# A change to a kernel

A Trainium2 kernel in Tile for eight cores. Each change is traced through the code before it is run; then its result is given, and at the end why.

## The inputs

The reference program's inputs, by name, type and shape, before any split over the cores:

~~~text
L0_attn_a_x: bfloat16 [2, 2048, 256]
L0_attn_a_w_qkv: bfloat16 [256, 768]
L0_attn_a_w_out: bfloat16 [256, 256]
L0_attn_a_pos_bias: bfloat16 [44, 16]
L0_attn_a_scale_embed: bfloat16 [44, 16]
L0_attn_a_if_gain: bfloat16 [16]
L0_attn_b_Wqkv: bfloat16 [256, 768]
L0_attn_b_Wo: bfloat16 [256, 256]
L0_ffn_W1: bfloat16 [8, 1024, 256]
L0_ffn_b1: bfloat16 [8, 1024]
L0_ffn_W2: bfloat16 [8, 256, 1024]
L0_ffn_b2: bfloat16 [8, 256]
~~~

## The kernel

This version passes the check below.

~~~python
import numpy as np
import ml_dtypes
import concourse.bass as bass
from concourse import mybir
BF = mybir.dt.bfloat16
F32 = mybir.dt.float32
AF = mybir.ActivationFunctionType
ALU = mybir.AluOpType
GROUP = [list(range(8))]
DIAG = [128, 96, 384]
EPS = 1e-5
LO, HI = 1e-26, 1e26
def input_shard_spec():
    w = ("core_a", "core_b", "hbm")
    return {
        "L0_ffn_W1": (w, None, None),
        "L0_ffn_b1": (w, None),
        "L0_ffn_W2": (w, None, None),
        "L0_ffn_b2": (w, None),
    }
def _consts():
    p = np.arange(128)
    c = {}
    c["ident"] = np.eye(128)
    e = np.arange(16)
    c["hmask"] = np.concatenate([p[:, None] // 16 + 8 * ct == e[None, :] for ct in range(2)], 1).astype(float)
    gs = np.zeros((128, 128))
    gm = np.zeros((128, 2))
    for h in range(16):
        gs[h, p // 16 == h % 8] = 1.0
        gm[h, h // 8] = 1.0
    c["gsel"] = gs
    c["gmask"] = gm
    return c
BANKS = [[0, 1, 2], [3, 4, 10], [5, 6, 7], [8, 9]]
def _rope():
    inv = 1.0 / 10000.0 ** (np.arange(0, 16, 2, dtype=np.float32) / 16)
    fr = np.outer(np.arange(2048, dtype=np.float32), inv)
    emb = np.concatenate([fr, fr], -1)
    e = np.arange(128) % 16
    tab = np.stack([np.cos(emb).T[e], np.sin(emb).T[e]], 1)
    return tab.reshape(128, 2, 4, 512).transpose(2, 0, 1, 3)
def kernel(tc, ins, outs):
    nc = tc.nc
    bf = ml_dtypes.bfloat16
    cdict = _consts()
    offs, n = {}, 0
    for k, v in cdict.items():
        offs[k] = (n, n + v.shape[1])
        n += v.shape[1]
    cb_dram = nc.inline_tensor(np.concatenate(list(cdict.values()), 1).astype(bf), name="cbf")
    rope_dram = nc.inline_tensor(_rope().astype(bf), name="crope")
    indc = np.zeros((11, 4, 3))
    for b, gs in enumerate(BANKS):
        for u, g in enumerate(gs):
            indc[g, b, u] = 1.0
    ind_dram = nc.inline_tensor(indc.astype(bf), name="cind")
    fl = np.ones((8, 128, 2), np.float32)
    for r in (0, 4):
        fl[r, :, 0] = 0.0
        fl[r, :96, 1] = 0.0
    flag_dram = nc.inline_tensor(fl, name="cflag")
    deltas = list(range(41)) + DIAG
    tt = np.arange(512).reshape(4, 128).T
    neg_dram = nc.inline_tensor(np.where(tt[:, :, None] < np.array(deltas), -1e30, 0.0).astype(np.float32), name="cneg")
    x_d = ins["L0_attn_a_x"].rearrange("b t c -> (b t) c")
    out_d = outs[0].rearrange("b t c -> (b t) c")
    pid = nc.sync.partition_id()
    pidv = nc.vector.partition_id()
    with tc.sbuf_pool(name="per", bufs=1) as per, tc.sbuf_pool(name="wk", bufs=2) as wk, \
            tc.psum_pool(name="psm", bufs=1) as psm, \
            tc.tile_pool(name="dr", bufs=1, space=bass.MemoryType.DRAM) as dr:
        cnt = [0]
        state = {"mm": [6, 7, 0, 1], "i": 0}
        def bank(b, shape, dt=F32):
            cnt[0] += 1
            return psm.tile(shape, dt, name=f"ps{cnt[0]}", offset=2048 * b)
        def mm(shape, dt=F32):
            l = state["mm"]
            state["i"] += 1
            return bank(l[state["i"] % len(l)], shape, dt)
        def AP(t, dims):
            return bass.AP(tensor=t.tensor, offset=t.offset, ap=[list(t.ap[0])] + dims)
        xb = per.tile([128, 7, 256], BF, name="xb")
        hs = nc.s_assert_within((pid * 512 + 3712) & 4095, 0, 3712,
                                skip_runtime_bounds_check_because="a multiple of 512 plus 128, modulo 4096, is at most 3712")
        nc.sync.dma_start(out=xb[:, 0:3, :], in_=x_d[bass.ds(hs, 384), :].rearrange("(n p) c -> p n c", p=128))
        x_own = x_d[bass.ds(pid * 512, 512), :].rearrange("(n p) c -> p n c", p=128)
        nc.sync.dma_start(out=xb[:, 3:4, :], in_=x_own[:, 0:1, :])
        nc.sync.dma_start(out=xb[:, 4:7, :], in_=x_own[:, 1:4, :])
        flg = per.tile([128, 2], F32, name="flg")
        nc.sync.dma_start(out=flg[:], in_=flag_dram[bass.ds(pid, 1), :, :].rearrange("o p c -> (o p) c"))
        cb = per.tile([128, n], BF, name="cb")
        nc.scalar.dma_start(out=cb[:], in_=cb_dram[:, :])
        wa = per.tile([128, 2, 768], BF, name="wa")
        nc.scalar.dma_start(out=wa[:], in_=ins["L0_attn_a_w_qkv"].rearrange("(k p) n -> p k n", p=128))
        sem_in = per.tile([44, 16], BF, name="sem_in")
        nc.scalar.dma_start(out=sem_in[:], in_=ins["L0_attn_a_scale_embed"][:, :])
        warm = per.tile([1, 1], F32, name="warm")
        nc.vector.memset(warm[:], 0.0)
        nc.scalar.activation(warm[:], warm[:], AF.Exp)
        pbx = per.tile([11, 4, 32], BF, name="pbx")
        nc.vector.memset(pbx[:], 0.0)
        pb_d = ins["L0_attn_a_pos_bias"]
        for par in range(2):
            nc.sync.dma_start(out=pbx[5 * par:5 * par + 5, :, 0:16], in_=pb_d[0:40, :].rearrange("(g j u) h -> u g j h", g=5, u=2)[par])
        nc.sync.dma_start(out=pbx[10:11, :, 0:16], in_=pb_d[40:44, :].rearrange("(o j) h -> o j h", o=1))
        ind = per.tile([11, 4, 3], BF, name="ind")
        nc.sync.dma_start(out=ind[:], in_=ind_dram[:, :, :])
        gain = per.tile([16, 1], BF, name="gain")
        nc.sync.dma_start(out=gain[:], in_=ins["L0_attn_a_if_gain"].rearrange("(a b) -> a b", b=1))
        z = wk.tile([128, 2688], BF, name="Ph", bufs=3)
        nc.gpsimd.memset(z[:], 0.0)
        Dm = [dr.tile([128, 2688], BF, name=f"Dm{i}") for i in range(4)]
        Dh = dr.tile([40, 1280], BF, name="Dh")
        nc.sync.dma_start(out=Dh[:, :], in_=z[0:40, 0:1280])
        nc.sync.dma_start(out=Dm[0][:, :], in_=z[:])
        w12 = wk.tile([128, 2, 2048], BF, name="every")
        w1 = w12[:, 0, :].rearrange("p (a b) -> p a b", a=8)
        w2 = w12[:, 1, :].rearrange("p (a b) -> p a b", a=2)
        nc.sync.dma_start(out=w1, in_=ins["L0_ffn_W1"].rearrange("g (k p) n -> p (g k) n", p=128))
        nc.sync.dma_start(out=w2, in_=ins["L0_ffn_W2"].rearrange("g (k p) n -> p (g k) n", p=128))
        wo_raw = per.tile([128, 2, 256], BF, name="wo_raw")
        nc.sync.dma_start(out=wo_raw[:], in_=ins["L0_attn_a_w_out"].rearrange("(k p) n -> p k n", p=128))
        b1n = per.tile([8, 128], BF, name="b1n")
        nc.sync.dma_start(out=b1n[:], in_=ins["L0_ffn_b1"].rearrange("g (k p) -> (g k) p", p=128))
        b2 = per.tile([1, 256], BF, name="b2")
        nc.sync.dma_start(out=b2[:], in_=ins["L0_ffn_b2"][:, :])
        wbq = per.tile([128, 2, 768], BF, name="wbq")
        nc.sync.dma_start(out=wbq[:], in_=ins["L0_attn_b_Wqkv"].rearrange("(k p) n -> p k n", p=128))
        tabs = per.tile([128, 2, 512], BF, name="tabs")
        nc.sync.dma_start(out=tabs[:], in_=rope_dram[bass.ds(pid & 3, 1), :, :, :].rearrange("o p s t -> (o p) s t"))
        wob = per.tile([128, 2, 256], BF, name="wob")
        nc.sync.dma_start(out=wob[:], in_=ins["L0_attn_b_Wo"].rearrange("(k p) n -> p k n", p=128))
        for i in range(1, 4):
            nc.sync.dma_start(out=Dm[i][:, :], in_=z[:])
        def C(k):
            return cb[:, offs[k][0]:offs[k][1]]
        ident = C("ident")
        nhalf = per.tile([128, 8], F32, name="nhalf")
        nc.vector.memset(nhalf[:], -0.5)
        ones1 = per.tile([1, 168], BF, name="ones1")
        nc.vector.memset(ones1[:], 1.0)
        zrow = per.tile([1, 272], BF, name="zrow")
        nc.vector.memset(zrow[:], 0.0)
        onec = per.tile([128, 1], BF, name="onec")
        nc.vector.memset(onec[:], 1.0)
        kT = per.tile([128, 2, 896], BF, name="kT")
        qe = per.tile([128, 2, 600], BF, name="qe")
        qo = per.tile([128, 2, 600], BF, name="qo")
        for t_ in (qe, qo):
            nc.vector.memset(t_[:, :, 0:40], 0.0)
            nc.vector.memset(t_[:, :, 548:600], 0.0)
        VB = [per.tile([128, 4, 16, 17], BF, name=f"VB{c}") for c in range(4)]
        V = per.tile([128, 12, 16, 17], BF, name="V")
        nc.gpsimd.memset(V[:, :, :, 16:17], 1.0)
        for c in range(4):
            nc.gpsimd.memset(VB[c][:, :, :, 16:17], 1.0)
        recs = per.tile([128, 8, 16], F32, name="recs")
        hmf = per.tile([128, 8], F32, name="hmf")
        nc.gpsimd.tensor_copy(hmf[:], C("hmask")[:, 0:8])
        okt = per.tile([128, 8, 16], BF, name="okt")
        x2 = per.tile([128, 4, 256], F32, name="x2")
        M = per.tile([128, 2, 256], BF, name="M")
        bM = per.tile([1, 256], BF, name="bM")
        woa = per.tile([128, 2, 256], BF, name="woa")
        def ln_stats(xs, nb, nm):
            st = wk.tile([128, nb, 6], F32, name="st" + nm)
            mv = wk.tile([128, nb, 2], F32, name="mv" + nm)
            for b in range(nb):
                nc.vector.bn_stats(st[:, b, :], xs(b))
            for b in range(nb):
                nc.vector.bn_aggr(mv[:, b, :], st[:, b, :])
            ve = wk.tile([128, nb], F32, name="ve" + nm)
            nc.vector.tensor_scalar(ve[:], mv[:, :, 1], EPS, None, op0=ALU.add)
            return mv, ve
        def rstd(ve, nb, nm):
            rs = wk.tile([128, nb], F32, name="rs" + nm)
            nc.gpsimd.tensor_tensor(rs[:], ve[:], nhalf[:, 0:nb], op=ALU.pow)
            return rs
        def copy(act, dst, src):
            (nc.scalar.copy if act else nc.vector.tensor_copy)(dst, src)
        xT = per.tile([128, 2, 896], BF, name="xT")
        lnA = {}
        def stats_a(bl, nm):
            mv, ve = ln_stats(lambda b: xb[:, bl[b], :], len(bl), nm)
            rs = rstd(ve, len(bl), nm)
            for i, b in enumerate(bl):
                lnA[b] = (mv[:, i, 0:1], rs[:, i:i + 1])
        def norm_a(bl):
            tps = []
            for b, act in bl:
                xn = wk.tile([128, 256], BF, name="xna", bufs=4)
                nc.vector.tensor_scalar(xn[:], xb[:, b, :], *lnA[b], op0=ALU.subtract, op1=ALU.mult)
                tp = mm([128, 2, 128], BF)
                for k in range(2):
                    nc.tensor.transpose(tp[:, k, :], xn[:, 128 * k:128 * k + 128], ident)
                if act:
                    nc.scalar.copy(xT[:, :, 128 * b:128 * b + 128], tp[:])
                else:
                    tps.append((b, tp))
            for b, tp in tps:
                nc.vector.tensor_copy(xT[:, :, 128 * b:128 * b + 128], tp[:])
        def qproj(ct, a, b):
            ps = mm([128, 512])
            for k in range(2):
                nc.tensor.matmul(ps[:, 0:b - a], lhsT=wa[:, k, 128 * ct:128 * ct + 128], rhs=xT[:, k, 384 + a:384 + b], start=(k == 0), stop=(k == 1))
            copy(a > 0, qe[:, ct, 40 + a:40 + b], ps[:, 0:b - a])
            return lambda: nc.scalar.copy(qo[:, ct, 39 + a:39 + b], ps[:, 0:b - a])
        def kproj(ct, a, b, parts):
            ps = mm([128, 512])
            for k in range(2):
                nc.tensor.matmul(ps[:, 0:b - a], lhsT=wa[:, k, 256 + 128 * ct:384 + 128 * ct], rhs=xT[:, k, a:b], start=(k == 0), stop=(k == 1))
            return [lambda u=u, v=v: nc.scalar.copy(kT[:, ct, u:v], ps[:, u - a:v - a]) for (u, v) in parts]
        def vproj(b, act=True):
            a, nt = (128 * b, 128) if b < 7 else ((384 - 96 + 128 * (b - 7), 128) if b < 11 else (344, 40))
            ps = mm([128, 256])
            for k in range(2):
                nc.tensor.matmul(ps[0:nt, :], lhsT=xT[:, k, a:a + nt], rhs=wa[:, k, 512:768], start=(k == 0), stop=(k == 1))
            src = ps[0:nt, :].rearrange("p (h d) -> p h d", d=16)
            if b in (0, 1, 2, 7, 11):
                f = 1 if b == 7 else 0
                nc.scalar.activation(V[0:nt, b, :, 0:16], src, AF.Copy, scale=flg[0:nt, f:f + 1])
            else:
                copy(act, V[0:nt, b, :, 0:16], src)
        wse = per.tile([128, 2, 44, 16], BF, name="wse")
        def prep_wse():
            sprep = per.tile([44, 8, 16], BF, name="sprep")
            nc.gpsimd.tensor_copy(sprep[:], AP(sem_in[:], [[0, 8], [1, 16]]))
            seps = mm([128, 64])
            nc.tensor.matmul(seps[:, 0:44], lhsT=sprep[:].rearrange("p a b -> p (a b)"), rhs=ident[0:44, 0:44], start=True, stop=True)
            sew = per.tile([128, 44], F32, name="sew")
            def scale():
                nc.vector.tensor_scalar(sew[:], seps[:, 0:44], 1.0, 0.25, op0=ALU.add, op1=ALU.mult)
            def rest():
                for ct in range(2):
                    nc.gpsimd.tensor_tensor(wse[:, ct], AP(C("hmask")[:, 16 * ct:16 * ct + 16], [[0, 44], [1, 16]]), AP(sew[:], [[1, 44], [0, 16]]), op=ALU.mult)
                for b in (0, 1, 2, 7, 11):
                    f = 1 if b == 7 else 0
                    nc.gpsimd.tensor_scalar(V[:, b, :, 16], V[:, b, :, 16], flg[:, f:f + 1], None, op0=ALU.mult)
            return scale, rest
        def prep_ffn():
            w2T = wk.tile([128, 8, 256], BF, name="w2T", bufs=1)
            for o8 in range(8):
                tp = mm([128, 2, 128], BF)
                for k in range(2):
                    nc.tensor.transpose(tp[:, k, :], w2[:, k, 128 * o8:128 * o8 + 128], ident)
                nc.scalar.copy(w2T[:, o8, :].rearrange("p (a b) -> p a b", a=2), tp[:])
            b1p = mm([128, 8], BF)
            nc.tensor.transpose(b1p[:], b1n[:], ident[0:8, 0:8])
            b1T = per.tile([128, 8], BF, name="b1T")
            nc.scalar.copy(b1T[:], b1p[:])
            yield
            for k in range(2):
                ps = mm([128, 256])
                for o8 in range(8):
                    nc.tensor.matmul(ps[:], lhsT=w1[:, o8, 128 * k:128 * k + 128], rhs=w2T[:, o8, :], start=(o8 == 0), stop=(o8 == 7))
                nc.scalar.copy(M[:, k, :], ps[:])
                yield
            ps = mm([1, 256])
            for o8 in range(8):
                nc.tensor.matmul(ps[:], lhsT=b1T[:, o8:o8 + 1], rhs=w2T[:, o8, :], start=(o8 == 0), stop=False)
                if o8 == 3:
                    yield
            nc.tensor.matmul(ps[:], lhsT=ident[0:1, 0:1], rhs=b2[:], start=False, stop=True)
            nc.scalar.copy(bM[:], ps[:])
        def prep_woa():
            gps = mm([128, 2])
            nc.tensor.matmul(gps[:], lhsT=C("gsel")[0:16, :], rhs=grhs[:], start=True, stop=True)
            gv = per.tile([128, 2], F32, name="gv")
            nc.scalar.copy(gv[:], gps[:])
            for k in range(2):
                nc.scalar.activation(woa[:, k, :], wo_raw[:, k, :], AF.Copy, scale=gv[:, k:k + 1])
        bMb = per.tile([128, 256], F32, name="bMb")
        def prep_bmb():
            ps = mm([128, 256])
            nc.tensor.matmul(ps[:], lhsT=ones1[:, 0:128], rhs=bM[:], start=True, stop=True)
            nc.scalar.copy(bMb[:], ps[:])
        wrot = per.tile([128, 2, 2, 16, 16], BF, name="wrot")
        grhs = per.tile([16, 2], BF, name="grhs")
        def prep_gain():
            gf = per.tile([16, 1], F32, name="gf")
            nc.gpsimd.tensor_copy(gf[:], gain[:])
            nc.gpsimd.tensor_scalar(grhs[:], C("gmask")[0:16, :], gf[:, 0:1], None, op0=ALU.mult)
        def prep_wrot():
            for k in range(2):
                src = wbq[:, k, 0:512].rearrange("p (w h d) -> p w h d", d=16, w=2)
                nc.gpsimd.tensor_scalar(wrot[:, k, :, :, 0:8], src[:, :, :, 8:16], -1.0, None, op0=ALU.mult)
                nc.gpsimd.tensor_copy(wrot[:, k, :, :, 8:16], src[:, :, :, 0:8])
        Phs, prods, pts = {}, {}, {}
        Phh = per.tile([40, 80, 16], BF, name="Phh")
        def products(i, ct, fine=False):
            n0 = 168 if i == 0 else 128
            s_lo = -40 if i == 0 else 128 * i
            d = n0 - 128
            prod = wk.tile([128, 44, 168], BF, name="prod", bufs=3)
            prods[i, ct] = prod
            kd = kT[:, ct, 384 + 128 * i - 128:384 + 128 * i]
            qd = qe[:, ct, 40 + 128 * i:168 + 128 * i]
            if d:
                nc.gpsimd.memset(prod[:, 41:44, 0:d], 0.0)
            nc.gpsimd.tensor_tensor(prod[:, 41:43, d:n0], AP(qd, [[0, 2], [1, 128]]), AP(kd, [[32, 2], [1, 128]]), op=ALU.mult)
            nc.gpsimd.tensor_tensor(prod[:, 43, d:n0], qd, kT[:, ct, 128 * i:128 + 128 * i], op=ALU.mult)
            for par in range(2):
                ns = 21 - par
                qs = (qe, qo)[par][:, ct, s_lo + 40:s_lo + 40 + n0]
                kk = kT[:, ct, 384 + s_lo:384 + s_lo + n0]
                pieces = [(nc.vector, 0, 8), (nc.vector, 8, ns)]
                if ct == 1 and par == 1:
                    pieces = [(nc.gpsimd, 16, 20), (nc.vector, 0, 8), (nc.vector, 8, 16)]
                if fine:
                    pieces = [(e, j, min(j + 4, b_)) for (e, a_, b_) in pieces for j in range(a_, b_, 4)]
                for (eng, j0, j1) in pieces:
                    eng.tensor_tensor(prod[:, par + 2 * j0:par + 2 * j1 - 1:2, 0:n0],
                                      bass.AP(tensor=qs.tensor, offset=qs.offset + 2 * j0, ap=[list(qs.ap[0]), [2, j1 - j0], [1, n0]]),
                                      AP(kk, [[0, j1 - j0], [1, n0]]), op=ALU.mult)
                    if eng is nc.vector:
                        yield
        SLOTS = [[8 * g + 2 * j for j in range(4)] for g in range(5)] + [[8 * g + 2 * j + 1 for j in range(4)] for g in range(5)] + [[40, 41, 42, 43]]
        scs, pTs = {}, {}
        def scores(i, ct):
            n0 = 168 if i == 0 else 128
            if ct == 0:
                scs[i] = [bank(2 + b, [128, 3, 168]) for b in range(4)]
                pTs[i] = wk.tile([128, 11, 168], BF, name="pT", bufs=1)
                for b in range(4):
                    nc.tensor.matmul(scs[i][b][:, :, 0:n0], lhsT=pbx[:].rearrange("g a b -> g (a b)"), rhs=AP(ind[:, b, :], [[1, 3], [0, n0]]), start=True, stop=False, skip_group_check=True)
            for b, gs in enumerate(BANKS):
                for u, g in enumerate(gs):
                    for j, sl in enumerate(SLOTS[g]):
                        nc.tensor.matmul(scs[i][b][32 * j:32 * j + 16, u, 0:n0], lhsT=wse[:, ct, sl, :], rhs=prods[i, ct][:, sl, 0:n0],
                                         start=False, stop=(ct == 1), skip_group_check=True, tile_position=(0, 32 * j))
                if ct == 1:
                    for u, g in enumerate(gs):
                        if u == 0 and g != gs[-1] and gs[1] == g + 1:
                            m = 3 if gs[-1] == g + 2 else 2
                            nc.scalar.activation(pTs[i][:, g:g + m, 0:n0], scs[i][b][:, 0:m, 0:n0], AF.Exp)
                        elif g == 10:
                            nc.scalar.activation(pTs[i][:, g, 0:n0], scs[i][b][:, u, 0:n0], AF.Exp)
                if b == 1:
                    yield
        def scores_late(i):
            pTs[i] = wk.tile([128, 11, 168], BF, name="pT", bufs=1)
            for b, gs in enumerate(BANKS):
                sc = bank(5, [128, 3, 168])
                nc.tensor.matmul(sc[:, :, 0:128], lhsT=pbx[:].rearrange("g a b -> g (a b)"), rhs=AP(ind[:, b, :], [[1, 3], [0, 128]]), start=True, stop=False, skip_group_check=True)
                for ct in range(2):
                    for u, g in enumerate(gs):
                        for j, sl in enumerate(SLOTS[g]):
                            nc.tensor.matmul(sc[32 * j:32 * j + 16, u, 0:128], lhsT=wse[:, ct, sl, :], rhs=prods[i, ct][:, sl, 0:128],
                                             start=False, stop=(ct == 1), skip_group_check=True, tile_position=(0, 32 * j))
                    if ct == 0:
                        yield
                m = 2 if gs[-1] == 10 else len(gs)
                nc.scalar.activation(pTs[i][:, gs[0]:gs[0] + m, 0:128], sc[:, 0:m, 0:128], AF.Exp)
                if m < len(gs):
                    nc.scalar.activation(pTs[i][:, 10, 0:128], sc[:, m, 0:128], AF.Exp)
                yield
        def to_keys(i, bks=(0, 1), act=True):
            jobs = [("m", 40 if i == 0 else 0, 128, bks)]
            if i == 0:
                jobs.append(("h", 0, 40, (6, 7)))
            todo = []
            for (nm, lo, nt, bb) in jobs:
                pts[i, nm] = pt = wk.tile([nt, 704], BF, name="pt" + nm, bufs=2 if nm == "m" else 1)
                tp = [bank(b_, [128, 8, 4, 32], BF) for b_ in bb]
                for u, gs in enumerate(([0, 1, 2, 3, 4, 10], [5, 6, 7, 8, 9])):
                    for v, g in enumerate(gs):
                        nc.tensor.transpose(tp[u][0:nt, v].rearrange("p a b -> p (a b)"), pTs[i][:, g, lo:lo + nt], ident)
                copy(act, AP(pt[:], [[128, 5], [32, 4], [1, 16]]), tp[0][0:nt, 0:5, :, 0:16])
                copy(act, AP(pt[:, 640:704], [[16, 4], [1, 16]]), tp[0][0:nt, 5, :, 0:16])
                copy(act, AP(pt[:, 16:704], [[128, 5], [32, 4], [1, 16]]), tp[1][0:nt, 0:5, :, 0:16])
                hold = Phh
                if nm == "m":
                    hold = Phs[i] = wk.tile([128, 168, 16], BF, name="Ph", bufs=3)
                todo.append((Dm[i][:, :] if nm == "m" else Dh[:, :], 2688 if nm == "m" else 1280, pt, nt, hold))
            for (dram, pitch, pt, nt, hold) in todo:
                sk = bass.AP(tensor=dram.tensor, offset=dram.offset, ap=[[pitch + 16, nt], [1, 656]])
                nc.sync.dma_start(out=sk, in_=pt[0:nt, 0:656])
            for (dram, pitch, pt, nt, hold) in todo:
                nc.sync.dma_start(out=hold[:].rearrange("p t h -> p (t h)"), in_=dram)
        xg = per.tile([128, 4, 2, 128], BF, name="xg")
        def attn_out(src, wo, xres, xdst, nm, bk, act, ok=None):
            rec = recs[:, ok] if ok is not None else wk.tile([128, 16], F32, name="rec" + nm)[:]
            nc.vector.reciprocal(rec, src[:, :, 16])
            at = wk.tile([128, 16, 16], BF, name="at")
            nc.vector.tensor_tensor(at[:], src[:, :, 0:16], AP(rec, [[1, 16], [0, 16]]), op=ALU.mult)
            yield
            tp = bank(bk, [128, 2, 128], BF)
            for k in range(2):
                nc.tensor.transpose(tp[:, k, :], at[:, 8 * k:8 * k + 8, :].rearrange("p a b -> p (a b)"), ident)
            aT = wk.tile([128, 2, 128], BF, name="aT")
            copy(act and nm == "B", aT[:], tp[:])
            yield
            ps = bank(bk, [128, 256])
            for k in range(2):
                nc.tensor.matmul(ps[:], lhsT=aT[:, k, :], rhs=wo[:, k, :], start=(k == 0), stop=(k == 1))
            nc.vector.tensor_tensor(xdst, ps[:], xres, op=ALU.add)
        def ffn_blk(x, dst, nm, bk, act, lag=False, aside=None):
            mv, ve = ln_stats(lambda b: x, 1, nm)
            xc = wk.tile([128, 256], BF, name="xc")
            nc.vector.tensor_scalar(xc[:], x, mv[:, 0, 0:1], None, op0=ALU.subtract)
            rs = rstd(ve, 1, nm)
            if aside:
                aside()
            yield
            if lag:
                yield
            x1b = wk.tile([128, 256], F32, name="xb")
            nc.gpsimd.tensor_tensor(x1b[:], x, bMb[:], op=ALU.add)
            tp = bank(bk, [128, 2, 128], BF)
            for k in range(2):
                nc.tensor.transpose(tp[:, k, :], xc[:, 128 * k:128 * k + 128], ident)
            xT_ = wk.tile([128, 2, 128], BF, name="fT")
            copy(act, xT_[:], tp[:])
            yield
            ps = bank(bk, [128, 256])
            for k in range(2):
                nc.tensor.matmul(ps[:], lhsT=xT_[:, k, :], rhs=M[:, k, :], start=(k == 0), stop=(k == 1))
            nc.vector.scalar_tensor_tensor(out=dst, in0=ps[:], scalar=rs[:, 0:1], in1=x1b[:], op0=ALU.mult, op1=ALU.add)
        QM = per.tile([128, 4, 2, 8, 128], BF, name="QM")
        KT = [per.tile([128, 4, 2, 128], BF, name=f"KT{c}") for c in range(4)]
        acc = [per.tile([128, 16, 17], F32, name=f"acc{q}") for q in range(2)]
        accd = set()
        arrived = {}
        def gather(dst, src):
            with tc.collective(replica_groups=GROUP, shared_outs=[dst[:]], sems=1) as cc:
                (recv,) = cc.sems
                cc.remote_dma_broadcast_einops(dst[:], src, remote_sem=recv, repeat="R p f -> S p R f")
                cc.wait_inc(recv, 16, acquire=[dst[:]])
        roped = {}
        def rope_mm(c, w, bk):
            ps = bank(bk, [128, 2, 2, 128])
            for ct in range(2):
                if ct and c >= 2:
                    yield
                for k in range(2):
                    o_ = 256 * w + 128 * ct
                    nc.tensor.matmul(ps[:, 0, ct, :], lhsT=wbq[:, k, o_:o_ + 128], rhs=xg[:, c, k, :], start=(k == 0), stop=(k == 1))
                for k in range(2):
                    nc.tensor.matmul(ps[:, 1, ct, :], lhsT=wrot[:, k, w, 8 * ct:8 * ct + 8, :].rearrange("p a b -> p (a b)"),
                                     rhs=xg[:, c, k, :], start=(k == 0), stop=(k == 1))
            roped[c, w] = ps
        def rope_ew(c, ps, dst):
            m_ = wk.tile([128, 2, 2, 128], BF, name="ropem")
            for s in range(2):
                nc.vector.tensor_tensor(m_[:, s], ps[:, s], AP(tabs[:, s, 128 * c:128 * c + 128], [[0, 2], [1, 128]]), op=ALU.mult)
            nc.vector.tensor_tensor(dst, m_[:, 0], m_[:, 1], op=ALU.add)
        def chain(i):
            bk = 6 + i % 2
            Wd = wk.tile([128, 3, 16, 17], BF, name="Wd")
            for di in range(3):
                vb = {0: 2, 1: 7, 2: 0}[di] + i
                pp_ = pts[i, "m"][:, 656 + 16 * di:672 + 16 * di]
                nc.gpsimd.tensor_tensor(Wd[:, di], V[:, vb], AP(pp_, [[1, 16], [0, 17]]), op=ALU.mult)
            yield
            o = bank(bk, [128, 16, 17])
            of = o[:].rearrange("p h e -> p (h e)")
            for di in range(3):
                nc.tensor.matmul(of, lhsT=ident, rhs=Wd[:, di].rearrange("p h e -> p (h e)"), start=(di == 0), stop=False, skip_group_check=True)
            yield
            for h in range(16):
                if i == 0:
                    nc.tensor.matmul(o[0:40, h, :], lhsT=Phh[:, 40:80, h], rhs=V[0:40, 11, h, :], start=False, stop=False, skip_group_check=True)
                else:
                    nc.tensor.matmul(o[0:40, h, :], lhsT=Phs[i - 1][:, 128:168, h], rhs=V[:, 2 + i, h, :], start=False, stop=False, skip_group_check=True)
                    if h == 7 and i >= 2:
                        yield
            yield
            for h in range(16):
                nc.tensor.matmul(o[:, h, :], lhsT=Phs[i][:, 0:128, h], rhs=V[:, 3 + i, h, :], start=False, stop=(h == 15), skip_group_check=True)
                if h == 7 and i >= 2:
                    yield
            yield
            yield from post(i, o, i)
        def post(i, o, ok=None):
            bk = 6 + i % 2
            act = i <= 1
            yield from attn_out(o, woa, xb[:, 3 + i, :], x2[:, i, :], "A", bk, act, ok)
            yield from ffn_blk(x2[:, i, :], x2[:, i, :], "f", bk, act, i >= 2)
            mv, ve = ln_stats(lambda b: x2[:, i, :], 1, "g")
            rs = rstd(ve, 1, "g")
            yield
            if i >= 2:
                yield
                yield
            xn = wk.tile([128, 256], BF, name="xng")
            nc.vector.tensor_scalar(xn[:], x2[:, i, :], mv[:, 0, 0:1], rs[:, 0:1], op0=ALU.subtract, op1=ALU.mult)
            yield
            tp = bank(bk, [128, 2, 128], BF)
            for k in range(2):
                nc.tensor.transpose(tp[:, k, :], xn[:, 128 * k:128 * k + 128], ident)
            copy(act, xg[:, i], tp[:])
            yield
            kv = wk.tile([128, 512], BF, name="kv")
            every = wk.tile([128, 8, 512], BF, name="every")
            psv = bank(bk if i else 0, [128, 256])
            if i == 0:
                yield from rope_mm(i, 1, bk)
            for k in range(2):
                nc.tensor.matmul(psv[:], lhsT=xg[:, i, k, :], rhs=wbq[:, k, 512:768], start=(k == 0), stop=(k == 1))
            if i:
                copy(act, kv[:, 256:512], psv[:])
                yield
                yield from rope_mm(i, 1, bk)
            rope_ew(i, roped[i, 1], kv[:, 0:256].rearrange("p (a b) -> p a b", a=2))
            if i == 0:
                copy(act, kv[:, 256:512], psv[:])
            arrived[i] = every
            gather(every, kv[:])
            if i:
                sides.append(later(i))
            yield
            if i:
                yield
            yield from rope_mm(i, 0, bk)
            qr = wk.tile([128, 2, 128], BF, name="qr")
            rope_ew(i, roped[i, 0], qr[:])
            if i:
                sides.append(masks(i, qr))
            else:
                run(masks(i, qr))
        def masks(i, qr):
            for hh in range(8):
                nc.vector.tensor_scalar(QM[:, i, :, hh, :], qr[:], hmf[:, hh:hh + 1], None, op0=ALU.mult)
                if i and hh % 2:
                    yield
        sides = []
        def wait_tile(n_):
            while tile_no[0] < n_:
                yield
        def later(c):
            yield from wait_tile(max(tile_no[0], 1) + 4)
            unpack(c)
        base = nc.s_assert_within(pidv & 4, 0, 4, skip_runtime_bounds_check_because="only bit 2 is kept")
        def unpack(c, parts=(0, 1)):
            if 0 in parts:
                nc.vector.tensor_copy(KT[c][:].rearrange("p s a t -> p s (a t)"), arrived[c][:, bass.ds(base, 4), 0:256])
            if 1 in parts:
                nc.vector.tensor_copy(VB[c][:, :, :, 0:16], arrived[c][:, bass.ds(base, 4), 256:512].rearrange("p s (h d) -> p s h d", d=16))
        tile_no = [0]
        bg = []
        def stream(passes):
            tiles = []
            for n_, (q, ks, last) in enumerate(passes):
                tl = [(c, ct, gp, sp) for c in ks for ct in range(2) for gp in range(2) for sp in range(2)]
                ps_ = {"q": q, "bank": 4 + n_ % 2, "last": last}
                tiles += [(ps_, t, j == 0, j == len(tl) - 1) for j, t in enumerate(tl)]
            pend = []
            def flush(ps_, t, first, last, pt):
                c, ct, gp, sp = t
                q = ps_["q"]
                if first:
                    ps_["O"] = bank(ps_["bank"], [128, 16, 17])
                    nc.tensor.matmul(ps_["O"][:].rearrange("p h e -> p (h e)"), lhsT=ones1[:, 0:128], rhs=zrow[:], start=True, stop=False, skip_group_check=True)
                O = ps_["O"]
                for s in range(2):
                    for hh in range(4):
                        h = 8 * ct + 4 * gp + hh
                        nc.tensor.matmul(O[:, h, :], lhsT=pt[:, s, hh, :], rhs=VB[c][:, 2 * sp + s, h, :],
                                         start=False, stop=(last and s + hh == 4), skip_group_check=True)
                if last:
                    if q in accd:
                        nc.vector.tensor_tensor(acc[q][:], O[:], acc[q][:], op=ALU.add)
                    elif not ps_["last"]:
                        nc.vector.tensor_copy(acc[q][:], O[:])
                        accd.add(q)
                    if ps_["last"]:
                        bg.append(tail(q, src=acc[q] if q in accd else O))
            for (ps_, t, first, last) in tiles:
                c, ct, gp, sp = t
                st = bank(2 * (tile_no[0] % 2), [128, 2, 4, 128])
                tile_no[0] += 1
                for s in range(2):
                    nc.tensor.matmul(st[:, s], lhsT=KT[c][:, 2 * sp + s, ct, :], rhs=QM[:, ps_["q"], ct, 4 * gp:4 * gp + 4, :], start=True, stop=True)
                pt = wk.tile([128, 2, 4, 128], BF, name="pb", bufs=4)
                nc.scalar.activation(pt[:], st[:], AF.Exp, scale=0.25)
                pend.append((ps_, t, first, last, pt))
                if len(pend) > 2:
                    flush(*pend.pop(0))
                yield
            while pend:
                flush(*pend.pop(0))
        def in_range(fin):
            cl = wk.tile([128, 8, 16], F32, name="cl", bufs=1)
            nc.vector.tensor_scalar(cl[:], recs[:], LO, HI, op0=ALU.max, op1=ALU.min)
            nc.vector.tensor_tensor(okt[:], cl[:], recs[:], op=ALU.is_equal)
            nc.vector.tensor_reduce(fin[:, 256:257], okt[:].rearrange("p a b -> p (a b)"), mybir.AxisListType.X, ALU.min)
        def tail(q, fast=True, src=None):
            bk = 6 + q % 2
            act = q == 3
            x3 = wk.tile([128, 256], F32, name="x3")
            yield from attn_out(src or acc[q % 2], wob, x2[:, q, :], x3[:], "B", bk, act, 4 + q if fast else None)
            w = 258 if fast and q == 3 else 256
            fin = wk.tile([128, 258], BF, name="fin")
            if w > 256:
                nc.gpsimd.memset(fin[:, 256:258], 0.0)
            yield from ffn_blk(x3[:], fin[:, 0:256], "t", bk, act, fast and q < 3, (lambda: in_range(fin)) if w > 256 else None)
            ev = wk.tile([128, 8, w], BF, name="every")
            gather(ev, fin[:, 0:w])
            yield
            if w > 256:
                arrived["ok"] = ev
            nc.sync.dma_start(out=out_d[:, :].rearrange("(r i p) c -> i p r c", r=8, p=128)[q], in_=ev[:, :, 0:256])
        def shifted_a(i, Vd, pbrow, neg):
            sc = bank(0, [128, 2, 512])
            for b in range(2):
                nc.tensor.matmul(sc[:, b, 0:352], lhsT=ones1[:, 0:128], rhs=pbrow[:, 352 * b:352 * b + 352], start=True, stop=False, skip_group_check=True)
            for ct in range(2):
                for sl, dl in enumerate(deltas):
                    pr = wk.tile([128, 256], BF, name="xng")
                    k0 = 384 + 128 * i - dl
                    nc.vector.tensor_tensor(pr[:, 0:128], qe[:, ct, 40 + 128 * i:168 + 128 * i], kT[:, ct, k0:k0 + 128], op=ALU.mult)
                    c0 = 16 * (sl % 22)
                    nc.tensor.matmul(sc[:, sl // 22, c0:c0 + 16], lhsT=pr[:, 0:128], rhs=wse[:, ct, sl, :], start=False, stop=(ct == 1), skip_group_check=True)
            ss = wk.tile([128, 44, 16], F32, name="prod", bufs=3)
            for b in range(2):
                nc.vector.tensor_tensor(ss[:, 22 * b:22 * b + 22], sc[:, b, 0:352].rearrange("p (s h) -> p s h", h=16),
                                        AP(neg[:, i, 22 * b:22 * b + 22], [[1, 22], [0, 16]]), op=ALU.add)
            mx = wk.tile([128, 16], F32, name="recA")
            nc.vector.tensor_reduce(mx[:], ss[:].rearrange("p s h -> p h s"), mybir.AxisListType.X, ALU.max)
            nc.vector.tensor_tensor(ss[:], ss[:], AP(mx[:], [[0, 44], [1, 16]]), op=ALU.subtract)
            nc.scalar.activation(ss[:], ss[:], AF.Exp)
            o = wk.tile([128, 16, 17], F32, name="every")
            for sl, dl in enumerate(deltas):
                vs = wk.tile([128, 16, 17], BF, name="pb", bufs=4)
                r0 = 384 + 128 * i - dl
                nc.sync.dma_start(out=vs[:].rearrange("p h e -> p (h e)"), in_=Vd[r0:r0 + 128, :])
                pv = o if sl == 0 else wk.tile([128, 16, 17], F32, name="Wd")
                nc.vector.tensor_tensor(pv[:], vs[:], AP(ss[:, sl, :], [[1, 16], [0, 17]]), op=ALU.mult)
                if sl:
                    nc.vector.tensor_tensor(o[:], o[:], pv[:], op=ALU.add)
            return o
        def shifted_b(q):
            O = bank(4, [128, 16, 17])
            nc.tensor.matmul(O[:].rearrange("p h e -> p (h e)"), lhsT=ones1[:, 0:128], rhs=zrow[:], start=True, stop=False, skip_group_check=True)
            for h in range(16):
                ct = h // 8
                S = bank(0, [128, 4, 512])
                for c in range(4):
                    nc.tensor.matmul(S[:, c].rearrange("p (s t) -> p s t", s=4), lhsT=QM[:, q, ct, h % 8, :], rhs=KT[c][:, :, ct, :], start=True, stop=True)
                mx = wk.tile([128, 1], F32, name="mxB")
                nc.vector.tensor_reduce(mx[:], S[:].rearrange("p c t -> p (c t)"), mybir.AxisListType.X, ALU.max)
                nc.vector.tensor_scalar(mx[:], mx[:], -0.25, None, op0=ALU.mult)
                pq = wk.tile([128, 2048], BF, name="Ph", bufs=3)
                nc.scalar.activation(pq[:], S[:].rearrange("p c t -> p (c t)"), AF.Exp, bias=mx[:, 0:1], scale=0.25)
                pk = wk.tile([128, 16, 128], BF, name="Ph", bufs=3)
                for u in range(2):
                    tp = bank(5 + u, [128, 8, 128], BF)
                    for j in range(8):
                        nc.tensor.transpose(tp[:, j, :], pq[:, 1024 * u + 128 * j:1024 * u + 128 * j + 128], ident)
                    nc.vector.tensor_copy(pk[:, 8 * u:8 * u + 8, :], tp[:])
                for j in range(16):
                    nc.tensor.matmul(O[:, h, :], lhsT=pk[:, j, :], rhs=VB[j // 4][:, j % 4, h, :], start=False, stop=(j == 15), skip_group_check=True)
            nc.vector.tensor_copy(acc[q % 2][:], O[:])
        def shifted():
            Vd = dr.tile([896, 272], BF, name="Vd")
            nc.sync.dma_start(out=Vd[:, :].rearrange("(n p) c -> p n c", p=128), in_=V[:, 0:7].rearrange("p n h e -> p n (h e)"))
            neg = wk.tile([128, 4, 44], F32, name="Ph", bufs=3)
            nc.sync.dma_start(out=neg[:], in_=neg_dram[:, :, :])
            nf = wk.tile([128, 1], F32, name="mxB")
            nc.vector.tensor_scalar(nf[:], flg[:, 0:1], -1.0, 1.0, op0=ALU.mult, op1=ALU.add)
            nc.vector.tensor_scalar(neg[:], neg[:], nf[:, 0:1], None, op0=ALU.mult)
            pbrow = wk.tile([1, 704], BF, name="pT", bufs=1)
            nc.sync.dma_start(out=pbrow[:], in_=pb_d[:, :].rearrange("(o j) h -> o (j h)", o=1))
            for i in range(4):
                run(post(i, shifted_a(i, Vd, pbrow, neg)))
                unpack(i)
            for q in range(4):
                shifted_b(q)
                run(tail(q, False))
        def run(g, k=1000):
            for _ in range(k):
                if next(g, "end") == "end":
                    return False
            return True
        with tc.manual_schedule(engines={mybir.EngineType.PE, mybir.EngineType.Activation, mybir.EngineType.DVE,
                                         mybir.EngineType.Pool, mybir.EngineType.SP}):
            state["mm"] = [6, 7, 0, 1, 2, 3, 4]
            scale, rest = prep_wse()
            wps = bank(5, [128, 512])
            for _ in range(10):
                nc.tensor.matmul(wps[:], lhsT=z[:, 0:128], rhs=z[:, 0:512], start=True, stop=True)
            stats_a([2, 1, 0, 3, 4], "a")
            scale()
            stats_a([5, 6], "b")
            rest()
            norm_a([(3, True), (4, True), (2, True), (0, False), (1, True), (5, False), (6, True)])
            kqs = []
            for ct in range(2):
                kc = kproj(ct, 0, 512, [(256, 512), (0, 256)])
                kc[0]()
                qproj(ct, 0, 256)()
                kqs.append(kc[1])
            for f in kqs:
                f()
            run(products(0, 0))
            for b in (11, 3, 2, 7, 0):
                vproj(b)
            for ct in range(2):
                kproj(ct, 512, 896, [(512, 896)])[0]()
                qproj(ct, 256, 512)()
            state["mm"] = [6, 7, 0, 1]
            run(products(0, 1))
            prep_wrot()
            prep_gain()
            junk = wk.tile([128, 1], BF, name="junk", bufs=1)
            nc.vector.tensor_copy(junk[:], cb[:, bass.ds(base, 1)])
            def keep_warm(k, b=1):
                wps_ = bank(b, [128, 512])
                for _ in range(k):
                    nc.tensor.matmul(wps_[:], lhsT=ident, rhs=wa[:, 0, 0:512], start=True, stop=True)
            def keep_warm(k, b=1):
                wps_ = bank(b, [128, 512])
                for _ in range(k):
                    nc.tensor.matmul(wps_[:], lhsT=ident, rhs=wa[:, 0, 0:512], start=True, stop=True)
            run(scores(0, 0))
            pf = prep_ffn()
            run(pf, 1)
            ch = [chain(i) for i in range(4)]
            run(products(1, 0))
            state["mm"] = [6, 7]
            run(scores(0, 1))
            to_keys(0)
            run(products(1, 1))
            run(ch[0], 1)
            run(scores(1, 0))
            prep_woa()
            run(scores(1, 1))
            to_keys(1)
            run(products(2, 0))
            run(products(2, 1))
            run(pf, 2)
            state["mm"] = [0, 1, 2, 3]
            p3, p31 = products(3, 0, True), products(3, 1)
            run(p3, 6)
            def go(*steps):
                for c in steps:
                    run(ch[c], 1)
            go(0, 0, 0, 0)
            for b in (4, 8, 1):
                vproj(b)
            go(1)
            run(p3, 2)
            go(0, 0)
            run(p3)
            run(pf)
            prep_bmb()
            go(0, 0)
            go(1, 1, 1)
            keep_warm(2)
            go(0, 1, 0, 1, 0, 1, 0)
            s2 = scores(2, 0)
            run(s2, 1)
            go(1)
            run(s2)
            unpack(0)
            go(1)
            run(scores(2, 1))
            state["mm"] = [6, 6]
            def third():
                to_keys(2, (5, 6), False)
                yield
                vproj(9, False)
                yield
                vproj(5, False)
                go(2)
                yield from p31
                yield from scores_late(3)
                to_keys(3, (5, 7), False)
                state["mm"] = [7, 7]
                yield
                vproj(10, False)
                yield
                vproj(6, False)
                go(3)
            sides.append(third())
            def main():
                yield from ch[1]
                yield from wait_tile(6)
                yield from ch[2]
                yield from wait_tile(26)
                yield from ch[3]
            bg.append(main())
            def pump():
                for lst in (bg, sides):
                    for g in lst[:1] if lst is bg else lst[:]:
                        if not run(g, 1):
                            lst.remove(g)
            for _ in stream([(0, [0, 1], False), (1, [0, 1, 2], False), (0, [2, 3], True), (1, [3], True),
                             (2, [0, 1, 2, 3], True), (3, [0, 1, 2, 3], True)]):
                pump()
            while bg or sides:
                pump()
            ps = bank(7, [1, 8])
            nc.tensor.matmul(ps[:], lhsT=onec[:], rhs=arrived["ok"][:, :, 256], start=True, stop=True)
            bad = per.tile([1, 1], mybir.dt.int32, name="bad")
            sm = per.tile([1, 1], F32, name="sm")
            nc.vector.tensor_reduce(sm[:], ps[:], mybir.AxisListType.X, ALU.add)
            nc.vector.tensor_scalar(bad[:], sm[:], 1023.5, None, op0=ALU.is_lt)
        rb = nc.values_load(bad[0:1, 0:1], min_val=0, max_val=1, skip_runtime_bounds_check_because="the result of a comparison")
        with tc.If(rb > 0):
            shifted()
~~~

## The check

Each version is built for the chip and then run in the instruction-level simulator with its race detector on. The run must end, and the outputs must be finite and agree with the reference within bounds. A version can fail by a data race, a semaphore race, a deadlock, NaN or inf, wrong values, a read of memory that it has not written, or a refusal by the build. The simulator fills memory that was never written with NaN and refuses most reads of bytes that still belong to an earlier tile. Tile gives a tile its slot at its first write; tiles of one tag take their slots in the order in which the code first writes them, while other ready work may be reordered; a deadlock over slots is found when the kernel is built.

## Change 1, to the kernel above

~~~diff
--- before.py
+++ after.py
@@ -420,7 +420,7 @@
             nc.vector.scalar_tensor_tensor(out=dst, in0=ps[:], scalar=rs[:, 0:1], in1=x1b[:], op0=ALU.mult, op1=ALU.add)
         QM = per.tile([128, 4, 2, 8, 128], BF, name="QM")
         KT = [per.tile([128, 4, 2, 128], BF, name=f"KT{c}") for c in range(4)]
-        acc = [per.tile([128, 16, 17], F32, name=f"acc{q}") for q in range(2)]
+        acc = [per.tile([128, 16, 17], F32, name=f"acc{q}") for q in range(3)]
         accd = set()
         arrived = {}
         def gather(dst, src):
@@ -542,9 +542,9 @@
         bg = []
         def stream(passes):
             tiles = []
-            for n_, (q, ks, last) in enumerate(passes):
+            for (q, ks, last, bk) in passes:
                 tl = [(c, ct, gp, sp) for c in ks for ct in range(2) for gp in range(2) for sp in range(2)]
-                ps_ = {"q": q, "bank": 4 + n_ % 2, "last": last}
+                ps_ = {"q": q, "bank": bk, "last": last}
                 tiles += [(ps_, t, j == 0, j == len(tl) - 1) for j, t in enumerate(tl)]
             pend = []
             def flush(ps_, t, first, last, pt):
@@ -765,6 +765,9 @@
                 yield
                 vproj(5, False)
                 go(2)
+                yield from paced(late3())
+                state["third"] = True
+            def late3():
                 yield from p31
                 yield from scores_late(3)
                 to_keys(3, (5, 7), False)
@@ -774,12 +777,17 @@
                 yield
                 vproj(6, False)
                 go(3)
+            def paced(g):
+                for _ in g:
+                    yield
+                    yield
             sides.append(third())
             def main():
                 yield from ch[1]
                 yield from wait_tile(6)
                 yield from ch[2]
-                yield from wait_tile(26)
+                while not state.get("third"):
+                    yield
                 yield from ch[3]
             bg.append(main())
             def pump():
@@ -787,8 +795,8 @@
                     for g in lst[:1] if lst is bg else lst[:]:
                         if not run(g, 1):
                             lst.remove(g)
-            for _ in stream([(0, [0, 1], False), (1, [0, 1, 2], False), (0, [2, 3], True), (1, [3], True),
-                             (2, [0, 1, 2, 3], True), (3, [0, 1, 2, 3], True)]):
+            for _ in stream([(0, [0, 1], False, 4), (1, [0, 1, 2], False, 4), (0, [2], False, 5), (2, [0, 1, 2], False, 4),
+                             (0, [3], True, 5), (1, [3], True, 4), (2, [3], True, 5), (3, [0, 1, 2, 3], True, 4)]):
                 pump()
             while bg or sides:
                 pump()
~~~

### Trace

1. The diff, hunk by hunk.
 - `acc` grows from two to three tiles `[128,16,17]` F32 in the bufs=1 pool `per`: 1088 more bytes per partition.
 - `stream` takes 4-tuples, and the bank of `O` comes from the tuple instead of `4 + n_ % 2`.
 - `third()` now ends with `yield from paced(late3())` and sets `state["third"]`. The rest of its body becomes `late3`, using banks 5 and 7 and tags `pT`, `prod`, `ptm`, `Ph`, `Wd`.
 - `paced` yields twice for each yield of `late3`, and `main` waits for the flag instead of tile 26.
 - There are eight passes, with q=2 split so that it uses `acc[2]`, and banks 4,4,5,4,5,4,5,4.

2. Does the third `acc` still fit?
 - `per`: 7562 through `gain`; 15498 with the sync-loaded weights through `wob`; 24796 with the small constants, `kT`, `qe` and `qo`; 40028 with `VB` and `V`; 62028 through `xg`; 86604 with `QM` and `KT`; 89876 with `acc` 3264, `bad` and `sm`.
 - `wk`: `Ph` 16128, `every` 16384, statistics about 800, `xna` 2048, `w2T` 4096, `prod` 3×14784=44352, `pT` 3696, `ptm`+`pth` 4224, `recA`+`recB` 256, `at`+`aT`+`xc`+`fT`+`xng` 5120, `xb` 2048, `ropem` 2048, `Wd` 3264, `kv` 2048, `qr` 1024, `pb` 8192, `cl` 512, `x3` 2048, `fin` 1032, others 10. Sum 119330.
 - The total is 209206. Padding small tiles to 32 bytes adds roughly 1300, giving about 210.5 thousand. The Trainium skill's SBUF page puts usable space at about 208 KiB, which is 212992. It fits, with about 2.4 KB left.

3. Pass boundaries. Each key block gives 2·2·2=8 tiles. Pass 0 is tiles 0-15, pass 1 16-39, pass 2 (q0,[2]) 40-47, pass 3 (q2,[0,1,2]) 48-71, pass 4 72-79, pass 5 80-87, pass 6 88-95, pass 7 96-127. `if len(pend) > 2` flushes tile j-2 while tile j is emitted. Pump k follows tile k-1, with `tile_no` equal to k.

4. Is bank 5 free when the stream takes it?
 - Pump 1 runs `to_keys(2, (5, 6), False)`, pump 2 `vproj(9)`, pump 3 `vproj(5)`, `go(2)` and the first step of `late3`.
 - `late3` yields 4 times in `p31` (two vector pieces per parity; the GpSimd piece does not yield), 8 times in `scores_late` (two per bank), then twice: 14. Item m falls on pump 3+2(m-1).
 - `scores_late` therefore runs through item 12, pump 25. `to_keys(3, (5, 7), False)` is in item 13, pump 27; `vproj(10)` in pump 29; `vproj(6)`, `go(3)` and the flag in pump 31.
 - The first bank-5 stream write is the flush of tile 40, during tile 42. Passes 0 and 1 both use bank 4, so no stream tile enters bank 5 while an `sc` lives across a yield. The old spacing finished by pump 17 because pass 1 had bank 5; the slower spacing matches the new banks.

5. Passes 0 and 1 share bank 4 back to back. The flush of tile 15, at tile 17, emits `nc.vector.tensor_copy(acc[q][:], O[:])`. The flush of tile 16, at tile 18, writes the new `O`. Program order puts the copy first, and Tile makes the new tile wait for the old one's readers. The copy depends only on instructions emitted earlier, so no cycle forms; PE merely stalls. The zeroing matmul with `start=True` then clears the bank after that release. From pass 2 on the banks alternate 5,4,5,4,5,4, and each `O` is consumed in its last flush before its bank returns. The last `O`, bank 4, stays for `tail(3)`, and no later unconditional code takes bank 4.

6. Banks 6 and 7. `main` first finishes `ch[1]`, on bank 7. Nine of its steps are done beforehand, so it yields 10th to 14th in pumps 1-5 and ends in pump 6. `ch[2]` (bank 6) then reaches yield k at pump 4+k and ends in pump 26. `to_keys(3)` and both late `vproj` calls use bank 7 in pumps 27-31, where `state["mm"] = [7, 7]` is already set. `ch[3]` enters bank 7 only from pump 32. Tails start at pump 82. No live tile is interleaved.

7. Are K, V and Q written before they are read?
 - `ch[2]` gathers at its yield 19, pump 23. `later(2)` waits to tile 27 and unpacks. `KT[2]` is first read at tile 32. `masks(2)` covers pumps 26-29, against a first read at tile 48.
 - `main` sees the flag at pump 32, and `ch[3]` reaches yield k at pump 30+k, so it gathers at pump 49. `later(3)` waits to 53 and runs `unpack(3)`. The old pass list would need `KT[3]` at tile 48, but the new one first reads it at tile 72.
 - `ch[3]` ends in pump 52; `masks(3)` runs in pumps 52-55; `QM[:, 3]` is read at tile 96. Each write precedes its read in program order, so Tile can record the dependence.

8. Do the delayed tiles break a tag's slots? `prod` for (3,1) first appears in pump 3 and reuses the slot of (2,0), already read by `scores(2, 0)`. `pT` for 3 follows the transposes of `to_keys(2)`. `ptm` for 3 takes the slot of 1, used up in `ch[1]`'s first step. `Phs[3]` takes `Phs[0]`'s slot, last read by chain 1. `Wd` for 3 reuses that of chain 1. For `every`, the slot of `every(3)` was `every(1)`'s, unpacked in pump 8; the first two tails need `unpack(2)` and `unpack(3)`, at pumps 27 and 53. No tile needs a release that is emitted after it.

9. Are the sums right? `accd` gains 0 in pass 0, 1 in pass 1, 2 in pass 3. Passes 2 and 4 add to `acc[0]`, pass 5 to `acc[1]`, pass 6 to `acc[2]`; each query covers blocks 0-3 once. q=3 has one last pass and takes `O`. `src=acc[q] if q in accd else O` indexes only 0, 1 or 2, and `acc[2]` is first written by the copy. The add has one PSUM input and F32 operands in SBUF, which is within the PSUM page's limit of one PSUM tensor input.

10. Control flow and collectives. `late3` and `paced` are defined before the first pump. The flag wait ends because `sides` runs independently of `bg`. Gather order remains blocks 0-3, then tails 0-3, the same on all cores; `tail(0)` takes pumps 82-88 and `tail(1)` starts at 90. `in_range` still runs in the last tail, after all eight `recs` rows. `shifted()` keeps `acc[q % 2]` for itself.

11. Weighing: the riskiest new access is bank 5 at tile 42 after paced `scores_late` and `to_keys(3)`; pass 1's move to bank 4 and the pump-27 end of that use close it. The SBUF margin is narrow but positive. The forecast is a pass.

Verdict before the run: it passes the check (chance of passing: 88 in 100).

### Result

The version passed the check.

## Why change 1 passed

A near version deadlocked:

~~~text
concourse.bass_interp.DeadlockException: Deadlock detected!
Tile ps111_1584 (needed by I-1585, InstMatmult from kernel.py::346) is waiting for a slot of tag 'offset=10240 bytes=2048 bufs=1 align_bytes=32' of pool 'psm' (bufs=1); all of that tag's slots are held by ps108_1555.
If the tiles on a line above must be live at the same time, raise bufs= for their tag or give some of them another tag.
If tiles on the same bytes must be live at the same time, give one of them other bytes, for example with offset= or a larger ring window.
Core 0, ins I-1586, InstMatmult from kernel.py::350 deadlocked waiting for instruction I-1585, InstMatmult from kernel.py::346 to start in instruction I-1586
[cut]
~~~

From that version to this one:

~~~diff
--- before.py
+++ after.py
@@ -543,7 +543,7 @@
         def stream(passes):
             tiles = []
-            for n_, (q, ks, last) in enumerate(passes):
+            for (q, ks, last, bk) in passes:
                 tl = [(c, ct, gp, sp) for c in ks for ct in range(2) for gp in range(2) for sp in range(2)]
-                ps_ = {"q": q, "bank": 4 + n_ % 2, "last": last}
+                ps_ = {"q": q, "bank": bk, "last": last}
                 tiles += [(ps_, t, j == 0, j == len(tl) - 1) for j, t in enumerate(tl)]
             pend = []
@@ -766,4 +766,7 @@
                 vproj(5, False)
                 go(2)
+                yield from paced(late3())
+                state["third"] = True
+            def late3():
                 yield from p31
                 yield from scores_late(3)
@@ -778,12 +781,12 @@
                 for _ in g:
                     yield
-                    if tile_no[0] % 2:
-                        yield
-            sides.append(paced(third()))
+                    yield
+            sides.append(third())
             def main():
                 yield from ch[1]
                 yield from wait_tile(6)
                 yield from ch[2]
-                yield from wait_tile(40)
+                while not state.get("third"):
+                    yield
                 yield from ch[3]
             bg.append(main())
@@ -793,6 +796,6 @@
                         if not run(g, 1):
                             lst.remove(g)
-            for _ in stream([(0, [0, 1], False), (1, [0, 1, 2], False), (0, [2], False), (2, [0, 1, 2], False),
-                             (0, [3], True), (1, [3], True), (2, [3], True), (3, [0, 1, 2, 3], True)]):
+            for _ in stream([(0, [0, 1], False, 4), (1, [0, 1, 2], False, 4), (0, [2], False, 5), (2, [0, 1, 2], False, 4),
+                             (0, [3], True, 5), (1, [3], True, 4), (2, [3], True, 5), (3, [0, 1, 2, 3], True, 4)]):
                 pump()
             while bg or sides:
~~~

The place most exposed is PSUM bank 5. `sc = bank(5, [128, 3, 168])` in `scores_late` lives across a yield, while the stream's `O` lives for a whole pass. The tuples `(0, [0, 1], False, 4), (1, [0, 1, 2], False, 4)` keep the stream out of bank 5 until the flush of tile 40, emitted with tile 42. Late work last takes bank 5 in pump 27, in `to_keys(3, (5, 7), False)`.

The near version had `4 + n_ % 2`, so pass 1 (tiles 16-39) opened `O` in bank 5 with tile 18. Its pacing put the four `sc` tiles of `scores_late` at pumps 12, 16, 20 and 24. The third met an `O` that stays open until the flush of tile 39, emitted with tile 41. The message fits: offset 10240 is 5 × 2048, with one slot. Counted back from the hunk headers, lines 346 and 350 are the bias matmul and the slot matmul of `scores_late`. The message does not name ps108, but the order of the `bank` calls does: pass 1's `O`, the `st` of tile 19, the `tp` of `ch[2]` in pump 20, then the third `sc`, so `O` is ps108 when that `sc` is ps111.

The deciding rule comes from code and message: one slot per bank offset, and under `tc.manual_schedule` the PE matmuls that would finish `O` are queued behind the one waiting. The kernel before the change had pass 1 in bank 5 too, but its unpaced `third()` last took bank 5 in pump 15. Slower pacing with the old banks beyond this near version: not run.

On a chip. No chip run of this version is shown, and a pass in the simulator leaves that open.

The trace in hindsight. Step 4 decided it: late items on pumps 3 to 29, `scores_late` to pump 25, the flag in pump 31, bank 5 first taken by the stream with tile 42. It also named why the old schedule was safe. Recounted: 14 items, nine earlier steps of `ch[1]`, `ch[2]` ending in pump 26, gathers at 23 and 49, and the 209206 bytes all hold. In step 2 the 1300 bytes of padding are an estimate; the pass settles that the build found room. It also settles that the build found no deadlock in the slot order of step 8 and, for the simulator, the sums of step 9.

To carry over. When background work that holds a PSUM bank across yields is slowed, or passes are reassigned to banks, lay its pumps beside the tile at which each pass opens and closes its accumulator in that bank.
